# A change to a kernel

A Trainium2 kernel in raw Bass. Each change is traced through the code before it is run; then its result is given, and at the end why.

## The inputs

The reference program's inputs, by name, type and shape:

~~~text
x: float32 [64, 64, 128]
ctx_1024: float32 [64, 64, 128]
L0_attn_Wq: float32 [128, 64]
L0_attn_Wk: float32 [128, 16]
L0_attn_Wv: float32 [128, 32]
L0_attn_Wp: float32 [128, 128]
L0_attn_bp: float32 [128]
L0_xattn_igate_kernel: float32 [384, 8]
L0_xattn_igate_bias: float32 [8]
L0_xattn_fgate_kernel: float32 [384, 8]
L0_xattn_fgate_bias: float32 [8]
L0_xattn_outnorm_weight: float32 [8, 16]
L0_ffn_ternary_weight: int32 [128, 128]
L0_ffn_bias: float32 [128]
L0_ffn_act_scale: float32 []
L1_attn_Wqkv_w: float32 [384, 128]
L1_attn_Wqkv_b: float32 [384]
L1_attn_out_w: float32 [128, 128]
L1_attn_out_b: float32 [128]
L1_xattn_w_q: float32 [128, 128]
L1_xattn_b_q: float32 [128]
L1_xattn_w_k: float32 [128, 128]
L1_xattn_b_k: float32 [128]
L1_xattn_w_v: float32 [128, 128]
L1_xattn_b_v: float32 [128]
L1_xattn_w_o: float32 [128, 128]
L1_xattn_b_o: float32 [128]
L1_ffn_Wg: float32 [8, 128]
L1_ffn_W1: float32 [8, 341, 128]
L1_ffn_W2: float32 [8, 341, 128]
L1_ffn_W3: float32 [8, 128, 341]
~~~

## The kernel

This version passes the check below. Parts that the changes do not touch are left out, as marked.

~~~python
from contextlib import ExitStack
import concourse.bass as bass
from concourse import mybir
ALU = mybir.AluOpType
ACT = mybir.ActivationFunctionType
AX = mybir.AxisListType
F32 = mybir.dt.float32
BF16 = mybir.dt.bfloat16
U32 = mybir.dt.uint32
P = 128
SEQ = 64
TPC = 4
CW = TPC * P
NCH = 8
NT = NCH * TPC
ROWS = 4
HELD = 4
DH = 8
LN_EPS = 1e-5
ROUND = 12582912.0
# ... lines 21 to 31 left out
C_ID, C_MB, C_CUM, C_PV, C_SEL, C_DEL, C_RST, C_HALF, C_IOTA, C_ROW = 0, 128, 130, 258, 386, 642, 650, 778, 810, 818
C_HEAD = 818 + 64
# ... lines 34 to 36 left out
W_Q, W_CQ, W_K, W_CK, W_V, W_BV, W_O, W_BO, W_VC, W_N = 0, 128, 192, 320, 384, 512, 640, 768, 896, 1024
def need(eng, sem, value):
    if isinstance(value, int) and value <= 0:
        return
    eng.wait_ge(sem, value)
# ... lines 42 to 45 left out
class Chain:
    def __init__(self, eng, sem):
        self.eng, self.sem, self.base, self.n = eng, sem, 0, 0
    def at(self, base):
        self.base, self.n = base, 0
    def link(self, ins):
        ins.then_inc(self.sem, 1)
        self.n += 1
        self.eng.wait_ge(self.sem, self.base + self.n)
def over_chunks(eng, chain, lens, prologue, body, epilogue=None):
    first, each = lens
    prologue()
    body(0, 0, True)
    if chain:
        assert chain.n == first, (chain.n, first)
    for c in range(1, NCH):
        if chain:
            chain.at((c - 1) * each + first)
        body(c, c % 2, c < NCH - 1)
        if chain and c < NCH - 1:
            assert chain.n == each, (chain.n, each)
    if epilogue:
        epilogue()
# ... lines 69 to 74 left out
def is_first(c):
    return isinstance(c, int) and c == 0
class Stage:
    def __init__(self, name, reps, scale, mask, kv_ctx, first):
        self.name, self.reps, self.scale, self.mask, self.kv_ctx, self.first = name, reps, scale, mask, kv_ctx, first
STAGES = [Stage("a0", 1, 0.5, 1, False, True), Stage("a1", 3, 8 ** -0.5, 0, False, False), Stage("a2", 1, 8 ** -0.5, None, True, False)]
N_MID = NT
N_END = NT + 3 * NT + NT
N_LAST = N_END + 20
# ... lines 84 to 87 left out
    order = [(0, c, 0, t) for c in range(NCH) for t in range(TPC)]
# ... lines 89 to 97 left out
STEPS = steps_of()
# ... lines 99 to 101 left out
    si, c = divmod(gc, NCH)
# ... lines 103 to 107 left out
def items_of():
    at = {n: [] for n in range(N_LAST)}
# ... lines 110 to 122 left out
        for p, ph, g in plan:
            put(n + p, (ph, g))
    a, x = NCH, 2 * NCH
# ... lines 126 to 132 stand in the diff
        unit(n, [(0, "k", c), (2, "v", c), (3, "x", c), (4, "out", a + 2 * u - 1), (5, "q", c), (7, "k", c + 1), (8, "x", c + 1)])
        if u > 1:
            unit(n, [(1, "gl", old), (6, "gr", old)])
# ... lines 136 to 153 left out
def mix_of():
    order = []
    for seg, (lo, hi) in enumerate(SEGMENTS):
# ... lines 157 to 161 left out
MIX = mix_of()
def order_of(phase):
    return {g: k for k, (ph, g) in enumerate(item for item in MIX if item[0] == phase)}
X_ORD, OUT_ORD = order_of("x"), order_of("out")
# ... lines 166 to 169 left out
    for k in range(2 * TPC):
        SENDS.setdefault(min(n + 1 + k, N_LAST - 1), []).append((g, k))
# ... lines 172 to 177 stand in the diff
    out_t = out.rearrange("(n p) d -> p n d", p=P)
    with ExitStack() as stack:
        def sb(name, shape, dt=F32):
            return stack.enter_context(nc.sbuf_tensor(name, shape, dt))
        def sem(name):
            return stack.enter_context(nc.semaphore(name))
# ... lines 184 to 187 left out
        ffw = sb("ffw", [P, P + 1])
        fft = sb("fft", [P, P], mybir.dt.int32)
        fftf = sb("fftf", [P, P])
        ffT = sb("ffT", [P, P])
        scl = sb("scl", [P, 8])
# ... lines 193 to 196 left out
        xres = sb("xres", [P, NT, P])
        ctxT = sb("ctxT", [P, NT * P])
        xs = sb("xs", [P, 2, CW])
        xT = sb("xT", [P, 2, CW])
        early = sb("early", [P, 6 * CW])
        kd = early[:, 0:2 * CW].rearrange("p (u k) -> p u k", u=2)
        mkbd = early[:, 2 * CW:6 * CW].rearrange("p (u a k) -> p u a k", u=2, a=2)
        q = sb("q", [P, HELD, CW])
# ... lines 205 to 210 stand in the diff
        PT = sb("PT", [P, 3, 2 * CW])
        rec = sb("rec", [P, 2, P])
# ... lines 213 to 222 left out
        mv = sb("mv", [P, NT, 2])
        rstd = sb("rstd", [P, NT])
        psS = stack.enter_context(nc.psum_tensor("psS", [P, ROWS * CW], F32))
        psT = stack.enter_context(nc.psum_tensor("psT", [P, 2 * CW], F32))
        psV = stack.enter_context(nc.psum_tensor("psV", [P, CW], F32))
        psX = stack.enter_context(nc.psum_tensor("psX", [P, CW], F32))
        ident = cst[:, C_ID:C_ID + P]
        prob = [sS[:, i, 0:CW] for i in range(2)]
        probT = [PT[:, i, 0:CW] for i in range(2)]
        pair = [psS[:, i * 2 * CW:(i + 1) * 2 * CW] for i in range(2)]
# ... lines 233 to 270 left out
        gl, ge, gx = (by_expert(32 * k) for k in range(3))
# ... lines 272 to 285 left out
        shiftb = cols(776, NT)
# ... lines 287 to 292 left out
        w_first = sem("w_first")
        w_in = sem("w_in")
        zeroed = sem("zeroed")
        zeroed_rest = sem("zeroed_rest")
        scaled = sem("scaled")
        N_ZERO, N_REST = 2, 7
        w_scaled = sem("w_scaled")
# ... lines 300 to 306 stand in the diff
        A = {k: sem(f"a_{k}") for k in (
            "x_in0", "x_in1", "x_norm", "x_kept", "mix_full", "mix_free", "k_up",
            "score", "copied", "peak", "shifted", "turned", "prob", "ctx_full", "ctx_done", "stat", "rstd", "dve")}
        M = {k: sem(f"m_{k}") for k in (
            "x_norm", "x_kept", "mix_full", "mix_free", "k_spread0", "k_spread1", "gate_abs", "gate_exp", "gate_ln", "gate_lf",
# ... lines 312 to 318 stand in the diff
            "xt", "xt_up", "h1", "sil", "h2", "hid", "ht", "ht_up", "y", "y_up", "var", "rstd", "shift", "normed", "stored")}
        x_in = [sem(f"g_x_in{r}") for r in range(RING)]
        y_out = [sem(f"g_y_out{r}") for r in range(RING)]
        y_in = [sem(f"g_y_in{c}") for c in range(N_IN)]
# ... lines 323 to 326 left out
        def _(sp):
            for dst, src in ((cst, c32), (wts[0], attn_w[0]), (cmask, c16)):
                sp.dma_start(dst[:, :], src).then_inc(w_first, 16)
# ... lines 330 to 384 left out
        def _(g):
# ... lines 386 to 394 left out
            def rstd_of(c, stat, done):
                g.wait_ge(stat, c + 1)
                g.tensor_tensor(rstd[:, bass.ts(c, TPC)], mv[:, bass.ts(c, TPC), 1], cst[:, C_HALF:C_HALF + TPC],
                                ALU.pow).then_inc(done, 1)
# ... lines 399 to 405 stand in the diff
                    g.tensor_tensor(dst, src, spread(bias.unsqueeze(1), [P, TPC, P]), ALU.add).then_inc(s["x_kept"], 1)
            def later_weights():
                g.wait_ge(w_in, N_W)
                for i in (1, 2):
                    g.tensor_scalar(wts[i][:, W_K:W_V], wts[i][:, W_K:W_V], STAGES[i].scale, None, ALU.mult).then_inc(scaled, 1)
                g.tensor_tensor(mlw[:, 16:32], mlw[:, 16:32], mlw[:, 32:48], ALU.add).then_inc(scaled, 1)
                g.tensor_scalar(fftf[:, :], fft[:, :], -1.0, None, ALU.add).then_inc(tern_f, 1)
                g.wait_ge(tern_f, 1)
            def values_place():
                g.wait_ge(A["mix_full"], MIX["ctx", NCH - 1] + 1)
# ... lines 416 to 420 left out
            def keep_item(gc):
                si, c = divmod(gc, NCH)
# ... lines 423 to 436 left out
            def shift(n):
# ... lines 438 to 442 left out
            def attention(seg):
# ... lines 444 to 447 left out
                for n in range(lo, SLOTS[seg] + 1):
# ... lines 449 to 454 left out
                    if n < SLOTS[seg]:
                        for ph, gc in items_at(seg, n):
                            if ph == "x":
# ... lines 458 to 469 stand in the diff
                    if c == 0:
                        g.wait_ge(G["filled"], 16 * N_FILL)
                    g.wait_ge(G["pos"], c + 1)
                    g.wait_ge(G["meta"], c + 1)
                    g.wait_ge(G["x_kept"], c + 1)
# ... lines 475 to 478 left out
            def ml_finish(c, u):
                hb3 = tmp[:, u, :].rearrange("p (g d) -> p g d", g=32)
                h3 = tmp[:, u, :].rearrange("p (t d) -> p t d", t=TPC)
                g.wait_ge(M["var"], c + 1)
                chain.link(g.tensor_tensor(hrs, hvar, cst[:, C_HALF:C_HALF + 32], ALU.pow))
                chain.link(g.tensor_tensor(hb3, hb3, head(hrs), ALU.mult))
# ... lines 485 to 503 stand in the diff
                g.wait_ge(x_in[r], 16 * (b // RING + 1))
                g.wait_ge(G["y_up"], b + 1)
                g.indirect_dma_start(yg[:, :], bass.IndirectOffsetOnAxis(xb[:, b % XRING, P:P + 1].bitcast(U32), 0), yb[:, r, :], None,
# ... lines 507 to 510 left out
        def _(pe):
            pe.wait_ge(w_first, 48)
            def turn_chunk(src, bank=psX):
                for t in range(TPC):
                    mm = pe.transpose(bank[:, t * P:(t + 1) * P], src[:, t * P:(t + 1) * P], ident)
                return mm
# ... lines 517 to 524 left out
            def gate(ph, c):
# ... lines 526 to 529 left out
                elif ph == "gl":
                    if c == 0:
                        pe.wait_ge(w_in, N_W)
                    pe.wait_ge(A["mix_free"], MIX["gx", 2 * NCH + c] + 1)
                    for t in range(TPC):
                        mm = pe.matmul(psX[:, t * NEXP:(t + 1) * NEXP], gxT[:, t * P:(t + 1) * P], mog[:, :], start=True, stop=True)
                else:
# ... lines 537 to 540 left out
                    for t in range(TPC - 1):
                        n = TPC - 1 - t
# ... lines 543 to 548 stand in the diff
                need(pe, A["mix_free"], MIX[ph, gc])
                if ph in ("gx", "gl", "gr"):
                    gate(ph, c).then_inc(A["mix_full"], 1)
# ... lines 552 to 557 stand in the diff
                    else:
                        pe.wait_ge(A["x_norm"], X_ORD[gc] - NCH + 1)
                    mm = turn_chunk(xs[:, u, :])
                elif ph == "ctx":
                    pe.wait_ge(A[f"x_in{u}"], 32 * (c // 2 + 1))
                    mm = turn_chunk(ctx_raw[u])
                elif ph in ("k", "q"):
# ... lines 565 to 567 left out
                    src = ctx_of(c) if st.kv_ctx and ph == "k" else xT[:, u, :]
# ... lines 569 to 607 left out
            def turn(n):
                need(pe, A["prob"], n)
                for j in range(8):
                    if j % 4 == 0:
                        pe.wait_ge(A["shifted"], 2 * n + 1 + j // 4)
                    mm = pe.transpose(psT[:, j * P:(j + 1) * P], sS[:, n % 4, j * P:(j + 1) * P], ident)
                mm.then_inc(A["turned"], 1)
            def mix(n):
                si, c, r, t = STEPS[n]
# ... lines 617 to 622 stand in the diff
                    for o in range(2):
                        for i in range(ROWS):
                            j = 2 * i + o
                            pe.matmul(psV[32 * i:32 * (i + 1), b * SEQ:(b + 1) * SEQ], vbd[gc % HELD][:, 2 * t + b, j, :],
# ... lines 627 to 635 left out
            def attention(seg, extra=()):
# ... lines 637 to 639 left out
                for n in range(lo, SLOTS[seg]):
# ... lines 641 to 649 left out
                    for ph in (ML_AT.get(n, ()) if seg == 0 else ()):
                        ml_prepare(0, 0, ph)
                    for ph, gc in items_at(seg, n):
# ... lines 653 to 660 stand in the diff
                    pe.wait_ge(M["x_norm"], c + 1)
                    mm = turn_chunk(xs[:, u, :])
                elif ph == "v":
                    mm = values(ctx_of(c), cst[:, C_PV:C_PV + P])
                elif ph == "pre":
                    if is_first(c):
                        pe.wait_ge(scaled, 3)
                    for t in range(TPC):
                        o = psX[:, t * 16:(t + 1) * 16]
                        pe.matmul(o, xT[:, u, t * P:(t + 1) * P], mlw[:, 0:16], start=True, stop=False)
                        mm = pe.matmul(o, ctx_of(c)[:, t * P:(t + 1) * P], mlw[:, 16:32], start=False, stop=True)
                elif ph == "cum":
                    pe.wait_ge(M["gate_lf"], c + 1)
                    mm = pe.matmul(psX[:, 0:32], cst[:, C_CUM:C_CUM + P], lf.rearrange("p t g -> p (t g)"), start=True, stop=True)
                elif ph == "a":
                    mm = pe.transpose(psX[0:32, 0:P], agate, ident)
                else:
                    mm = pe.transpose(psX[:, 0:P], gT[:, P:2 * P], ident)
                mm.then_inc(M["mix_full"], 1)
            attention(0)
            def ml_score(c, u, t):
                n = c * TPC + t
                need(pe, M["prod"], n)
# ... lines 684 to 690 stand in the diff
                for b in range(2):
                    o = t * P + b * SEQ
# ... lines 693 to 698 left out
                for b in range(2):
                    pe.matmul(psT[b * SEQ:(b + 1) * SEQ, CW:2 * CW].rearrange("p (a k) -> p a k", a=8),
# ... lines 701 to 707 stand in the diff
            def ml_turn(n, t):
                pe.wait_ge(M["prod"], n + 1)
                need(pe, M["turned_out"], n)
# ... lines 711 to 719 left out
                mm.then_inc(M["ctx_full"], 1)
            def ml_body(c, u, more):
# ... lines 722 to 757 stand in the diff
            def b_turn(b):
                need(pe, G["xt_up"], b)
                pe.wait_ge(x_in[b % RING], 16 * (b // RING + 1))
                pe.transpose(psX[:, 0:P], xb[:, b % XRING, 0:P], ident).then_inc(G["xt"], 1)
# ... lines 762 to 795 left out
        def _(act):
            def item(ph, gc):
                si, c = divmod(gc, NCH)
                st, wt, u, w = STAGES[si], wts[si], X_ORD[gc] % 2, gc % HELD
                if ph == "gx":
                    act.wait_ge(A["mix_full"], MIX[ph, gc] + 1)
                    act.copy(gxT, psX[:, :]).then_inc(A["mix_free"], 1)
                    act.copy(pay[c % NPAY][:, 1, :, 0:P], pay[c % NPAY][:, 0, :, 0:P]).then_inc(G["x_kept"], 1)
                    return
                if ph == "gr":
# ... lines 806 to 816 stand in the diff
                            ins = act.activation(kbd[w][:, b, :], kd[:, u, :], ACT.Copy, scale=cst[:, C_HEAD + b:C_HEAD + b + 1])
                        ins.then_inc(A["k_up"], 1)
                        return
                act.wait_ge(A["mix_full"], MIX[ph, gc] + 1)
                if ph == "x":
                    ins = act.copy(xT[:, u, :], psX[:, :])
                elif ph == "ctx":
                    ins = act.copy(ctx_of(c), psX[:, :])
                elif ph == "v":
# ... lines 826 to 829 left out
                    src = psX[:, :].rearrange("p (b j d) -> p b j d", b=2 * TPC, j=8)
                    for h2 in range(2):
                        rows = slice(h2 * SEQ, (h2 + 1) * SEQ)
                        for o in range(2):
                            d0 = 16 * o + 8 * h2
                            ins = act.copy(vbd[w][rows, :, o::2, d0:d0 + 8], src[rows, :, o::2, :])
                elif ph == "k":
                    for b in range(4):
                        ins = act.activation(kbd[w][:, b, :], psX[:, :], ACT.Identity, bias=wt[:, W_CK + b:W_CK + b + 1],
                                             scale=cst[:, C_HEAD + b:C_HEAD + b + 1])
                else:
                    ins = act.activation(q[:, w, :], psX[:, :], ACT.Identity, bias=wt[:, W_CQ:W_CQ + 1])
# ... lines 842 to 850 left out
            def attention(seg):
# ... lines 852 to 854 left out
                for n in range(lo, SLOTS[seg]):
# ... lines 856 to 858 left out
                        exps(n - LAG_T)
                    for ph, gc in items_at(seg, n):
# ... lines 861 to 870 stand in the diff
                    act.activation(flog, fabs, ACT.Exp).then_inc(M["gate_exp"], 1)
                    act.wait_ge(M["gate_exp"], c + 1)
                    act.activation(flog, flog, ACT.Ln, bias=1.0).then_inc(M["gate_ln"], 1)
                elif ph == "m":
                    act.wait_ge(M["nm"], c + 1)
                    act.activation(enm[u], enm[u], ACT.Exp).then_inc(M["enm"], TPC)
# ... lines 877 to 891 left out
            def ml_body(c, u, more):
                for i in range(TPC):
# ... lines 894 to 896 left out
                    ml_decay(c, i)
                    behind(c, u, i, 1, TPC, lambda n, uu, k: ml_turned(n, k, is_first(c) and k < 2))
# ... lines 899 to 904 stand in the diff
            for b in range(NBLK + 1):
                if b < NBLK:
                    need(act, G["hid"], b - 1)
                    act.wait_ge(G["h1"], b + 1)
                    act.activation(sil[b % 2], pair[b % 2][:, 0:HID], ACT.Silu).then_inc(G["sil"], 1)
# ... lines 910 to 914 left out
            for c in range(NCH):
                act.wait_ge(G["shift"], c + 1)
                for t in range(TPC):
                    n = c * TPC + t
                    ins = act.activation(xres[:, n, :], xres[:, n, :], ACT.Identity, bias=shiftb[:, n:n + 1], scale=rstd[:, n:n + 1])
                ins.then_inc(G["normed"], 1)
        @block.vector
        def _(dve):
            dve.wait_ge(w_first, 48)
            dve.tensor_scalar(wts[0][:, W_K:W_V], wts[0][:, W_K:W_V], STAGES[0].scale, None, ALU.mult).then_inc(w_scaled, 1)
            def normalise(c, u, s, prev):
                dve.wait_ge(prev, c + 1)
                if not (isinstance(c, int) and c < 2):
                    dve.wait_ge(s["x_kept"], c - 1)
                for t in range(TPC):
                    n = c * TPC + t
                    ins = dve.tensor_scalar(xs[:, u, t * P:(t + 1) * P], xres[:, n, :], mv[:, n, 0:1],
                                            rstd[:, bass.ts(n, 1)], ALU.subtract, ALU.mult)
                ins.then_inc(s["x_norm"], 1)
            def moments(chain, c, done, eps=LN_EPS):
                alone(dve)
                for t in range(TPC):
                    ins = dve.bn_stats(stats[:, t, :], xres[:, c * TPC + t, :])
                chain.link(ins)
                alone(dve)
                for t in range(TPC):
                    ins = dve.bn_aggr(mvs[:, t, :], stats[:, t, :])
                chain.link(ins)
                dve.tensor_scalar(mv[:, bass.ts(c, TPC), 0], mvs[:, :, 0], 0.0, None, ALU.add)
                dve.tensor_scalar(mv[:, bass.ts(c, TPC), 1], mvs[:, :, 1], eps, None, ALU.add).then_inc(done, 1)
            def norm_item(gc):
                si, c = divmod(gc, NCH)
                k = X_ORD[gc]
                u = k % 2
                if si == 1:
                    dve.wait_ge(F["rstd"], c + 1)
                else:
                    dve.wait_ge(A["rstd"], OUT_ORD[gc - NCH] + 1)
                if c >= 2 or si == 2:
# ... lines 954 to 960 stand in the diff
                                            rstd[:, bass.ts(n, 1)], ALU.subtract, ALU.mult)
                ins.then_inc(A["x_norm"], 1)
            def item(ph, gc):
                si, c = divmod(gc, NCH)
                st, wt, u, w = STAGES[si], wts[si], X_ORD[gc] % 2, gc % HELD
                if ph == "gl":
# ... lines 967 to 972 stand in the diff
                    dve.tensor_tensor(xres[:, bass.ts(c, TPC), :], psX[:, :].rearrange("p (n d) -> p n d", n=TPC),
                                      xres[:, bass.ts(c, TPC), :], ALU.add).then_inc(A["mix_free"], 1)
                    dve.wait_ge(A["mix_free"], MIX[ph, gc] + 1)
                    moments(a_chain, c, A["stat"])
                elif ph == "bias":
                    dve.wait_ge(A["mix_full"], MIX[ph, gc] + 1)
                    dve.tensor_tensor(wt[:, W_BO:W_BO + P], wt[:, W_BO:W_BO + P], psX[:, 0:P], ALU.add).then_inc(A["mix_free"], 1)
                elif st.first and ph in ("k", "q"):
                    dve.wait_ge(A["mix_full"], MIX[ph, gc] + 1)
                    if ph == "k" and gc >= 2:
                        dve.wait_ge(A["k_up"], gc - 1)
                    dst, cc = (kd[:, u, :], W_CK) if ph == "k" else (q[:, w, :], W_CQ)
                    dve.tensor_tensor(dst.rearrange("p (b k) -> p b k", b=8), psX[:, :].rearrange("p (b k) -> p b k", b=8),
                                      spread(wt[:, cc:cc + SEQ].unsqueeze(1), [P, 8, SEQ]), ALU.add).then_inc(A["mix_free"], 1)
                elif si == 1 and ph == "v":
                    dve.wait_ge(A["mix_full"], MIX[ph, gc] + 1)
                    src = psX[:, :].rearrange("p (b j d) -> p b j d", b=2 * TPC, j=8)
                    for h2 in range(2):
                        rows = slice(h2 * SEQ, (h2 + 1) * SEQ)
                        bv = wt[rows, W_BV + h2 * SEQ:W_BV + (h2 + 1) * SEQ].rearrange("p (j d) -> p j d", j=8)
                        for o in range(2):
                            d0 = 16 * o + 8 * h2
                            ins = dve.tensor_tensor(vbd[w][rows, :, o::2, d0:d0 + 8], src[rows, :, o::2, :],
# ... lines 996 to 1001 stand in the diff
                return spread(a.unsqueeze(2), [P, TPC, NEXP])
            def first_of(dst, scores, top):
# ... lines 1004 to 1007 left out
            def top(c, u):
                if c == 0:
                    g_chain.link(dve.memset(runs[:, 0, :], 0.0))
                dve.wait_ge(A["mix_full"], MIX["gl", 2 * NCH + c] + 1)
                dve.tensor_copy(gl, psX[:, 0:32].rearrange("p (t g) -> p t g", t=TPC)).then_inc(A["mix_free"], 1)
                dve.wait_ge(A["mix_free"], MIX["gl", 2 * NCH + c] + 1)
# ... lines 1014 to 1051 left out
            def context(n):
                si, c, r, t = STEPS[n]
# ... lines 1054 to 1057 left out
            def attention(seg):
# ... lines 1059 to 1061 left out
                for n in range(lo, SLOTS[seg]):
# ... lines 1063 to 1066 left out
                    for ph, gc in items_at(seg, n):
                        item(ph, gc)
                    for ph, gc in (items_at(seg, n + 1) if n + 1 < SLOTS[seg] else ()):
                        if ph == "x" and seg:
# ... lines 1071 to 1076 stand in the diff
                                ml_prepare(0, 0, "norm")
                        for ph in ML_AT.get(n, ()):
                            ml_prepare(0, 0, ph)
                            if ph == "pre":
# ... lines 1081 to 1087 stand in the diff
                    dve.wait_ge(M["gate_ln"], c + 1)
                    dve.scalar_tensor_tensor(lf, pre[:, :, 8:16], 0.0, flog, ALU.min, ALU.subtract).then_inc(M["gate_lf"], 1)
# ... lines 1090 to 1096 stand in the diff
                        for b in range(2):
                            o = h2 * 32 + b * 16
                            ins = dve.tensor_copy(vm[rows, u, :, :, o:o + 16], src[rows, :, b, :, :])
                    ins.then_inc(M["mix_free"], 1)
                elif ph == "pre":
                    dve.tensor_tensor(pre, psX[:, 0:64].rearrange("p (t g) -> p t g", t=TPC),
                                      spread(mlw[:, 48:64].unsqueeze(1), [P, TPC, 16]), ALU.add).then_inc(M["mix_free"], 1)
                    dve.wait_ge(M["mix_free"], n + 1)
                    dve.scalar_tensor_tensor(fabs, pre[:, :, 8:16], -1.0, pre[:, :, 8:16], ALU.mult, ALU.min).then_inc(M["gate_abs"], 1)
                elif ph == "cum":
                    chain.link(dve.tensor_copy(cum, psX[:, 0:32]))
                    dve.tensor_tensor(agate.rearrange("p (t g) -> p t g", t=TPC), pre[:, :, 0:8],
                                      cum.rearrange("p (t g) -> p t g", t=TPC), ALU.subtract).then_inc(M["mix_free"], 1)
                elif ph == "a":
                    chain.link(dve.tensor_copy(aT, psX[0:32, 0:P]))
                    chain.link(dve.tensor_tensor_scan(MT, cst[0:32, C_RST:C_RST + P], aT, 0.0, ALU.add, ALU.max))
                    a4 = aT.rearrange("p (b k) -> p b k", b=2).unsqueeze(2)
                    d4 = cst[0:32, C_DEL:C_DEL + 8].unsqueeze(1).unsqueeze(3)
                    dve.tensor_tensor(abd[0:32, u, :, :, :], spread(a4, [32, 2, 8, SEQ]), spread(d4, [32, 2, 8, SEQ]),
                                      ALU.mult).then_inc(M["mix_free"], 1)
                else:
                    dve.tensor_scalar(negM[u], psX[:, 0:32].rearrange("p (t g) -> p t g", t=TPC), -1.0, None,
                                      ALU.mult).then_inc(M["mix_free"], 1)
                    dve.wait_ge(M["mix_free"], n + 1)
                    dve.tensor_tensor(enm[u], negM[u], cum.rearrange("p (t g) -> p t g", t=TPC), ALU.subtract)\
                       .then_inc(M["nm"], 1)
            attention(0)
            def ml_ctx(n, u, t):
# ... lines 1125 to 1135 left out
                for b in range(2):
# ... lines 1137 to 1139 left out
                    ins = dve.tensor_tensor(hb[rows, t, :, :].rearrange("p (j h) d -> p j h d", j=4), src,
                                            spread(rec, [SEQ, 4, 2, 16]), ALU.mult)
                ins.then_inc(M["ctx_done"], 1)
            def ml_heads(c, u):
# ... lines 1144 to 1151 left out
                dve.tensor_scalar(hvar, hvar, 1.0 / 16, 1e-6, ALU.mult, ALU.add).then_inc(M["var"], 1)
            ml_chain = chain
            def ml_moments(c):
                dve.wait_ge(M["summed"], c + 1)
                moments(ml_chain, c, M["stat"])
            def ml_body(c, u, more):
                for i in range(TPC):
                    if more and i == 0:
                        ml_prepare(c + 1, 1 - u, "norm")
                    n = c * TPC + i
# ... lines 1162 to 1174 stand in the diff
                        ml_heads(c - 1, 1 - u)
                    if i == 3 and not is_first(c):
                        ml_moments(c - 1)
            def ff_weights():
                dve.wait_ge(w_in, N_W)
                scale, finite = Chain(dve, scl_done), scl[:, 3:4]
                scale.link(dve.memset(scl[:, 1:3], 0.0))
                scale.link(dve.tensor_scalar(scl[:, 4:5], scl[:, 0:1], 1e-5, None, ALU.max))
                scale.link(dve.reciprocal(scl[:, 5:6], scl[:, 4:5]))
                scale.link(dve.tensor_scalar(scl[:, 6:7], scl[:, 4:5], FMAX, None, ALU.is_le))
                scale.link(dve.tensor_tensor(finite, scl[:, 0:1], scl[:, 0:1], ALU.is_equal))
                scale.link(dve.tensor_tensor(finite, finite, scl[:, 6:7], ALU.mult))
# ... lines 1187 to 1226 stand in the diff
            by_block = spread(blocks.unsqueeze(2), [P, NBLK, NEXP - 1])
            dve.wait_ge(G["total"], 1)
            chain.link(dve.tensor_scalar(nblk, psX[:, 64:64 + NEXP], 1.0 / P, (P - 1.0) / P - 0.5 + 0.5 / P, ALU.mult, ALU.add))
# ... lines 1230 to 1272 left out
                dve.scalar_tensor_tensor(shiftb[:, part], mv[:, part, 0], -1.0, rstd[:, part], ALU.mult, ALU.mult).then_inc(G["shift"], 1)
# ... lines 1274 to 1328 left out
    ffw = np.zeros((P, P + 1), f32)
# ... lines 1330 to 1385 left out
~~~

## The check

Each version is built for the chip and then run in the instruction-level simulator with its race detector on. The run must end, and the outputs must be finite and agree with the reference within bounds. A version can fail by a data race, a semaphore race, a deadlock, NaN or inf, wrong values, a read of memory that it has not written, or a refusal by the build. The simulator fills memory that was never written with NaN and refuses most reads of bytes that still belong to an earlier tile. The race detector takes semaphore waits and drains, with what follows from them, as order. Queue order serves between TensorE's matmuls and transposes, except in the row-tile case below; on another engine it does not order a compute instruction's write after an earlier compute instruction's read, whatever the distance. It also counts as data races, when nothing orders them, two engines on one PSUM bank and 32-partition quadrant, reads included; two matmuls from different row tiles of one tiling mode into one bank and quadrant; and two Pool instructions in which different Q7 cores both read or both write the same 16 partitions, the cores being counted from each operand's start partition. A wait on an engine's compute instruction covers its earlier compute instructions. Most reads of SBUF or PSUM bytes last written under another tensor's name are refused, padding included.

## Change 1, to the kernel above

~~~diff
--- before.py
+++ after.py
@@ -126,7 +126,8 @@
     n = N_MID
     unit(n, [(0, "x", a + 1), (0, "k", a + 1), (1, "v", a + 1), (2, "q", a + 1), (5, "bias", x),
              (6, "x", a + 2), (7, "k", a + 2), (8, "v", a + 2), (9, "q", a + 2),
-             (12, "x", a + 3), (13, "k", a + 3), (14, "v", a + 3), (15, "q", a + 3), (23, "out", a)])
+             (12, "x", a + 3), (13, "k", a + 3), (14, "v", a + 3), (15, "q", a + 3), (23, "out", a),
+             (3, "ft", a + 6), (4, "fo", a + 6), (10, "ft", a + 7), (11, "fo", a + 7)])
     n += 24
     for u in range(1, UNITS):
         new, c, old = a + 2 * u + 2, x + 2 * u - 2, x + 2 * u - 3
@@ -172,6 +173,26 @@
 MP = ["x", "pre", "cum", "a", "v", "m"]
 NP_ = len(MP)
 MSLOT = {(0, 1): "x", (1, 0): "pre", (2, 0): "cum", (2, 1): "a", (3, 0): "v", (3, 1): "m"}
+N_WOVEN = NCH - 2
+def shared_at(c, i, half):
+    what = []
+    if (i, half) == (0, 0):
+        what = [("tern", 0)] if c == 0 else [("fo", c - 3)] if c >= 3 else []
+    elif (i, half) == (1, 1) and c >= 2:
+        what = [("ft", c - 2)]
+    elif (i, half) == (2, 1) and c == NCH - 1:
+        what = [("fo", c - 2)]
+    if c + 1 < NCH and (i, half) in MSLOT:
+        what = what + [(MSLOT[i, half], c + 1)]
+    return what
+def shared_order():
+    order = [(ph, 0) for ph in MP]
+    for c in range(NCH):
+        for i in range(TPC):
+            for half in range(2):
+                order += shared_at(c, i, half)
+    return {item: k for k, item in enumerate(order)}
+MLI = shared_order()
 def decoder(nc, x_in, ctx_in, c32, c16, attn_w, ml_w, ffn_w, ffn_t, ffn_s, moe_c, moe_g, moe_w12, moe_w3, xg, yg, out):
     x_t = x_in.rearrange("(n p) d -> p n d", p=P)
     ctx_t = ctx_in.rearrange("(n p) d -> p n d", p=P)
@@ -205,6 +226,7 @@
         kv = sb("kv", [P, 2 * HELD * 4 * CW])
         held = [kv[:, k * 4 * CW:(k + 1) * 4 * CW] for k in (6, 7, 0, 1, 4, 5, 2, 3)]
         kbd = [held[w].rearrange("p (b k) -> p b k", b=4) for w in range(HELD)]
+        xf, qn = kbd[HELD - 1][:, 0, :], kbd[HELD - 1][:, 1, :]
         vbd = [held[HELD + w].rearrange("p (a j d) -> p a j d", a=2 * TPC, j=8) for w in range(HELD)]
         vm = sb("vm", [P, 2, TPC, 4, 66])
         sS = sb("sS", [P, 4, 2 * CW])
@@ -300,7 +322,6 @@
         scl_done = sem("scl_done")
         scl_up = sem("scl_up")
         tern_f = sem("tern_f")
-        tern_T = sem("tern_T")
         N_W = 16 * 9
         N_IN = 3
         N_FILL = NEXP * REGION // (4 * P)
@@ -312,7 +333,7 @@
             "score", "decay", "prod", "turned", "turned_out", "ctx_full", "ctx_done", "nm", "enm", "ones",
             "pool", "summed", "stat", "rstd", "dve", "var")}
         F = {k: sem(f"f_{k}") for k in (
-            "x_norm", "x_kept", "x_turned", "quant", "out", "taken", "stat", "rstd", "dve")}
+            "x_norm", "x_kept", "shift", "quant", "stat", "rstd", "dve")}
         G = {k: sem(f"g_{k}") for k in (
             "x_norm", "x_kept", "gap", "exp", "top", "total", "pos", "meta",
             "sent0", "sent1", "sent2", "filled", "w_in", "dve",
@@ -399,7 +420,7 @@
             def keep(c, u, s, bias):
                 g.wait_ge(s["x_norm"], c + 1)
                 dst = xres[:, bass.ts(c, TPC), :]
-                src = xs[:, u, :].rearrange("p (n d) -> p n d", n=TPC)
+                src = (xs[:, u, :] if bias is None else xf).rearrange("p (n d) -> p n d", n=TPC)
                 if bias is None:
                     g.tensor_copy(dst, src).then_inc(s["x_kept"], 1)
                 else:
@@ -458,12 +479,25 @@
                                 keep_item(gc)
                     for gc, k in (SENDS.get(n, ()) if seg else ()):
                         send(gc - 2 * NCH, k)
+                    if seg:
+                        last_ff(n - N_MID)
                     if n == 3:
                         later_weights()
                     if n == NT - 2:
                         values_place()
                     if seg == 0 and n == NT + 1:
                         keep(0, 0, M, None)
+            def last_ff(p):
+                if p == 2:
+                    keep(NCH - 2, None, F, ffw[:, 0:P])
+                elif p == 4:
+                    rstd_of(NCH - 1, M["stat"], M["rstd"])
+                elif p == 6:
+                    rstd_of(NCH - 2, F["stat"], F["rstd"])
+                elif p == 8:
+                    keep(NCH - 1, None, F, ffw[:, 0:P])
+                elif p == 13:
+                    rstd_of(NCH - 1, F["stat"], F["rstd"])
             def send(c, k):
                 w, (s, t) = c % NPAY, divmod(k, TPC)
                 if k == 0:
@@ -485,19 +519,22 @@
                 chain.link(g.tensor_tensor(h3, h3, spread(mlw[:, 64:64 + P].unsqueeze(1), [P, TPC, P]), ALU.mult))
                 g.wait_ge(M["x_kept"], c + 1)
                 g.tensor_tensor(xres[:, bass.ts(c, TPC), :], h3, xres[:, bass.ts(c, TPC), :], ALU.add).then_inc(M["summed"], 1)
-                rstd_of(c, M["stat"], M["rstd"])
             def ml_body(c, u, more):
                 if more:
                     keep(c + 1, 1 - u, M, None)
-                if not is_first(c):
+                if c >= 2:
+                    keep(c - 2, None, F, ffw[:, 0:P])
+                if c >= 1:
                     ml_finish(c - 1, 1 - u)
+                if c >= 3:
+                    rstd_of(c - 3, F["stat"], F["rstd"])
+                if c >= 1:
+                    rstd_of(c - 1, M["stat"], M["rstd"])
             over_chunks(g, chain, (0, 3), lambda: None,
                         ml_body)
-            def ff_body(c, u, more):
-                if more:
-                    keep(c + 1, 1 - u, F, ffw[:, 0:P])
-                rstd_of(c, F["stat"], F["rstd"])
-            over_chunks(g, None, (0, 0), lambda: [keep(0, 0, F, ffw[:, 0:P]), ml_finish(NCH - 1, 1)], ff_body)
+            rstd_of(NCH - 3, F["stat"], F["rstd"])
+            chain.at(3 * (NCH - 1))
+            ml_finish(NCH - 1, 1)
             attention(1)
             for b in range(NBLK):
                 r = b % RING
@@ -543,6 +580,14 @@
                         pe.matmul(o[:, t + 1:, :], ones, spread(picks[:, t, :].unsqueeze(1), [P, n, NEXP]), start=False, stop=False)
                     mm = pe.matmul(o, ones, spread(runs[:, c, :].unsqueeze(1), [P, TPC, NEXP]), start=False, stop=True)
                 return mm
+            def ff_item(ph, c):
+                if ph == "ft":
+                    pe.wait_ge(F["x_norm"], c + 1)
+                    return turn_chunk(xf)
+                pe.wait_ge(F["quant"], c + 1)
+                for t in range(TPC):
+                    mm = pe.matmul(psX[:, t * P:(t + 1) * P], qn[:, t * P:(t + 1) * P], ffT[:, :], start=True, stop=True)
+                return mm
             def item(ph, gc):
                 si, c = divmod(gc, NCH)
                 st, wt, u = STAGES[si], wts[si], X_ORD[gc] % 2
@@ -552,6 +597,11 @@
                     return
                 if (ph, gc) == ("out", NCH - 1):
                     pe.wait_ge(M["mix_free"], NP_)
+                if (ph, gc) == ("x", NCH):
+                    pe.wait_ge(M["mix_free"], len(MLI))
+                if ph in ("ft", "fo"):
+                    ff_item(ph, c).then_inc(A["mix_full"], 1)
+                    return
                 if ph == "x":
                     if st.first:
                         pe.wait_ge(A[f"x_in{u}"], 32 * (c // 2 + 1))
@@ -617,6 +667,8 @@
                 gc = si * NCH + c
                 pe.wait_ge(A["prob"], n + 1)
                 need(pe, A["ctx_done"], n)
+                if n == N_MID:
+                    pe.wait_ge(M["ctx_done"], NCH * TPC)
                 if r == 0 and t == 0:
                     pe.wait_ge(A["mix_free"], MIX["v", gc] + 1)
                 for b in range(2):
@@ -653,8 +705,14 @@
                         if ph == "out" and gc == NCH - 1:
                             item(ph, gc)
             def ml_prepare(c, u, ph):
-                n = c * NP_ + MP.index(ph)
-                need(pe, M["mix_free"], n)
+                need(pe, M["mix_free"], MLI[ph, c])
+                if ph == "tern":
+                    pe.wait_ge(tern_f, 1)
+                    pe.transpose(psX[:, 0:P], fftf[:, :], ident).then_inc(M["mix_full"], 1)
+                    return
+                if ph in ("ft", "fo"):
+                    ff_item(ph, c).then_inc(M["mix_full"], 1)
+                    return
                 if ph == "x":
                     if c == 0:
                         pe.wait_ge(A["mix_free"], MIX["out", NCH - 2] + 1)
@@ -684,7 +742,7 @@
                 if n == 0:
                     pe.wait_ge(A["copied"], N_MID)
                 if t == 0:
-                    pe.wait_ge(M["mix_free"], (c + 1) * NP_ - 2)
+                    pe.wait_ge(M["mix_free"], MLI["a", c] + 1)
                     pe.wait_ge(M[f"k_spread{u}"], of_parity(c, u, 128))
                 dec = psT[:, CW:2 * CW].rearrange("p (a k) -> p a k", a=8)
                 m = cmask[:, P + SEQ:P + 2 * SEQ]
@@ -701,7 +759,7 @@
                               cst[0:32, C_SEL + t * SEQ:C_SEL + (t + 1) * SEQ], abd[0:32, u, b, :, :], start=False, stop=False,
                               skip_group_check=True)
                 if t == 0:
-                    pe.wait_ge(M["mix_free"], (c + 1) * NP_)
+                    pe.wait_ge(M["mix_free"], MLI["m", c] + 1)
                 mm = pe.matmul(dec, ident, spread(negM[u][:, t, :].unsqueeze(2), [P, 8, SEQ]), start=False, stop=True,
                           skip_group_check=True)
                 mm.then_inc(M["score"], 1)
@@ -722,36 +780,17 @@
                 for i in range(TPC):
                     ml_score(c, u, i)
                     behind(c, u, i, 1, TPC, lambda n, uu, k: ml_turn(n, k))
-                    if more and (i, 0) in MSLOT:
-                        ml_prepare(c + 1, 1 - u, MSLOT[i, 0])
+                    for ph, cc in shared_at(c, i, 0):
+                        ml_prepare(cc, cc % 2, ph)
                     behind(c, u, i, 2, TPC, ml_mix)
-                    if more and (i, 1) in MSLOT:
-                        ml_prepare(c + 1, 1 - u, MSLOT[i, 1])
+                    for ph, cc in shared_at(c, i, 1):
+                        ml_prepare(cc, cc % 2, ph)
             def ml_epilogue():
                 n = NCH * TPC
                 ml_turn(n - 1, 3)
                 ml_mix(n - 2, 1, 2)
                 ml_mix(n - 1, 1, 3)
             over_chunks(pe, None, (0, 0), lambda: None, ml_body, ml_epilogue)
-            pe.wait_ge(tern_f, 1)
-            pe.wait_ge(M["mix_free"], NCH * NP_)
-            pe.transpose(psX[:, 0:P], fftf[:, :], ident).then_inc(tern_T, 1)
-            def ff_turn(c, u):
-                pe.wait_ge(F["x_norm"], c + 1)
-                if not (isinstance(c, int) and c < 2):
-                    pe.wait_ge(F["quant"], c - 1)
-                for t in range(TPC):
-                    mm = pe.transpose(pair[u][:, t * P:(t + 1) * P], xs[:, u, t * P:(t + 1) * P], ident)
-                mm.then_inc(F["x_turned"], 1)
-            def ff_body(c, u, more):
-                pe.wait_ge(F["quant"], c + 1)
-                need(pe, F["taken"], c)
-                for t in range(TPC):
-                    mm = pe.matmul(psV[:, t * P:(t + 1) * P], xT[:, u, t * P:(t + 1) * P], ffT[:, :], start=True, stop=True)
-                mm.then_inc(F["out"], 1)
-                if more:
-                    ff_turn(c + 1, 1 - u)
-            over_chunks(pe, None, (0, 0), lambda: ff_turn(0, 0), ff_body)
             attention(1)
             pe.wait_ge(A["mix_free"], len(MIX))
             pe.matmul(psX[:, 64:64 + NEXP], moc[:, M_ONE:M_ONE + P], runs[:, NCH, :], start=True, stop=True).then_inc(G["total"], 1)
@@ -806,11 +845,14 @@
                     act.wait_ge(G["gap"], c + 1)
                     act.activation(gap[c % 2], gap[c % 2], ACT.Exp).then_inc(G["exp"], 1)
                     return
-                if ph in ("out", "bias", "gl") or st.first and ph == "q" or si == 1 and ph == "v":
+                if ph in ("out", "bias", "gl", "ft", "fo") or st.first and ph == "q" or si == 1 and ph == "v":
                     return
                 if ph == "k":
                     if gc >= HELD:
                         act.wait_ge(A["score"], LAST[before_in_slot(gc)] + 1)
+                    if gc == NCH + HELD - 1:
+                        act.wait_ge(A["mix_full"], MIX["fo", 2 * NCH - 1] + 1)
+                        act.wait_ge(F["x_kept"], NCH)
                     if st.first:
                         act.wait_ge(A["mix_free"], MIX[ph, gc] + 1)
                         for b in range(4):
@@ -861,10 +903,20 @@
                         item(ph, gc)
                     for ph in (ML_AT.get(n, ()) if seg == 0 else ()):
                         ml_prepare(0, 0, ph)
+                    if seg and n - N_MID in (1, 7):
+                        ff_norm(NCH - 2 + (n - N_MID == 7))
+            def ff_norm(c):
+                act.wait_ge(F["shift"], c + 1)
+                need(act, F["x_kept"], c)
+                need(act, F["quant"], c)
+                for t in range(TPC):
+                    n = c * TPC + t
+                    ins = act.activation(xf[:, t * P:(t + 1) * P], xres[:, n, :], ACT.Identity, bias=shiftb[:, n:n + 1],
+                                         scale=rstd[:, n:n + 1])
+                ins.then_inc(F["x_norm"], 1)
             def ml_prepare(c, u, ph):
-                n = c * NP_ + MP.index(ph)
                 if ph == "x":
-                    act.wait_ge(M["mix_full"], n + 1)
+                    act.wait_ge(M["mix_full"], MLI[ph, c] + 1)
                     act.copy(xT[:, u, :], psX[:, :]).then_inc(M["mix_free"], 1)
                 elif ph == "pre":
                     act.wait_ge(M["gate_abs"], c + 1)
@@ -899,6 +951,8 @@
                     for ph in (("x",), ("pre",), (), ("m",))[i]:
                         if more:
                             ml_prepare(c + 1, 1 - u, ph)
+                    if i == 0 and c >= 2:
+                        ff_norm(c - 2)
             over_chunks(act, None, (0, 0), lambda: None, ml_body,
                         lambda: ml_turned(NCH * TPC - 1, 3, False))
             attention(1)
@@ -954,7 +1008,8 @@
                     dve.wait_ge(A["x_kept"], k - 1)
                     dve.wait_ge(A["mix_full"], MIX["x", X_AT[k - 2]] + 1)
                 else:
-                    dve.wait_ge(F["x_kept"], NCH - 1 + c)
+                    dve.wait_ge(M["x_kept"], NCH - 1 + c)
+                    dve.wait_ge(M["mix_full"], MLI["x", NCH - 2 + c] + 1)
                 for t in range(TPC):
                     n = c * TPC + t
                     ins = dve.tensor_scalar(xs[:, u, t * P:(t + 1) * P], xres[:, n, :], mv[:, n, 0:1],
@@ -967,6 +1022,15 @@
                     top(c, c % 2)
                 elif ph == "gr":
                     ranks(c, c % 2)
+                elif ph == "ft":
+                    dve.wait_ge(A["mix_full"], MIX[ph, gc] + 1)
+                    ff_scale(c, A["mix_free"])
+                    ff_clip(c, A["mix_free"], MIX[ph, gc] + 1)
+                elif ph == "fo":
+                    dve.wait_ge(A["mix_full"], MIX[ph, gc] + 1)
+                    ff_add(c, A["mix_free"])
+                    dve.wait_ge(A["mix_free"], MIX[ph, gc] + 1)
+                    moments(f_chain, c, F["stat"])
                 elif ph == "out":
                     dve.wait_ge(A["x_kept"], X_ORD[gc] + 1)
                     dve.wait_ge(A["mix_full"], MIX[ph, gc] + 1)
@@ -996,6 +1060,21 @@
                                                     spread(bv[:, o::2, :].unsqueeze(1), [SEQ, 2 * TPC, 4, DH]), ALU.add)
                     ins.then_inc(A["mix_free"], 1)
             a_chain = Chain(dve, A["dve"])
+            f_chain = Chain(dve, F["dve"])
+            def ff_shift(c):
+                part = bass.ts(c, TPC)
+                dve.wait_ge(M["rstd"], c + 1)
+                dve.scalar_tensor_tensor(shiftb[:, part], mv[:, part, 0], -1.0, rstd[:, part], ALU.mult, ALU.mult).then_inc(F["shift"], 1)
+            def ff_scale(c, free):
+                dve.tensor_scalar(qn, psX[:, :], scl[:, 2:3], ROUND, ALU.mult, ALU.add).then_inc(free, 1)
+            def ff_clip(c, free, value):
+                dve.wait_ge(free, value)
+                f_chain.link(dve.tensor_scalar(qn, qn, -ROUND, 127.0, ALU.add, ALU.min))
+                dve.tensor_scalar(qn, qn, -127.0, scl[:, 1:2], ALU.max, ALU.mult).then_inc(F["quant"], 1)
+            def ff_add(c, free):
+                dve.wait_ge(F["x_kept"], c + 1)
+                dve.tensor_tensor(xres[:, bass.ts(c, TPC), :], psX[:, :].rearrange("p (n d) -> p n d", n=TPC),
+                                  xres[:, bass.ts(c, TPC), :], ALU.add).then_inc(free, 1)
             g_chain = Chain(dve, G["dve"])
             iota = spread(cst[:, C_IOTA:C_IOTA + 8].unsqueeze(1), [P, TPC, NEXP])
             def each(a):
@@ -1071,6 +1150,12 @@
                             norm_item(gc)
                         elif ph == "gx":
                             g_norm(gc - 2 * NCH)
+                    if n == N_MID and seg:
+                        ff_shift(NCH - 2)
+                    elif n == N_MID + 2 and seg:
+                        ml_moments(NCH - 1)
+                    elif n == N_MID + 6:
+                        ff_shift(NCH - 1)
                     if seg == 0:
                         for ph in ML_AT.get(n + 1, ()):
                             if ph == "x":
@@ -1081,7 +1166,7 @@
                                 ml_prepare(0, 0, "lf")
             chain = Chain(dve, M["dve"])
             def ml_prepare(c, u, ph):
-                n = c * NP_ + MP.index(ph) if ph in MP else None
+                n = MLI.get((ph, c))
                 if ph == "norm":
                     normalise(c, u, M, A["rstd"])
                 if ph == "lf":
@@ -1090,7 +1175,13 @@
                 if ph in ("norm", "lf", "x"):
                     return
                 dve.wait_ge(M["mix_full"], n + 1)
-                if ph == "v":
+                if ph == "tern":
+                    ff_weights()
+                elif ph == "ft":
+                    ff_scale(c, M["mix_free"])
+                elif ph == "fo":
+                    ff_add(c, M["mix_free"])
+                elif ph == "v":
                     src = psX[:, :].rearrange("p (t b j d) -> p t b j d", t=TPC, b=2, j=4)
                     for h2 in range(2):
                         rows = slice(h2 * SEQ, (h2 + 1) * SEQ)
@@ -1162,13 +1253,27 @@
                     dve.wait_ge(M["decay"], n + 1)
                     p4 = prob[i % 2].rearrange("p (i k) -> p i k", i=ROWS)
                     dve.scalar_tensor_tensor(p4, sS_bank[:, :, 0:P], 0.25, p4, ALU.mult, ALU.mult).then_inc(M["prod"], 1)
-                    if more and (i, 0) in MSLOT:
-                        ml_prepare(c + 1, 1 - u, MSLOT[i, 0])
-                    if more and i == 3:
-                        ml_prepare(c + 1, 1 - u, MSLOT[i, 1])
+                    for ph, cc in shared_at(c, i, 0):
+                        ml_prepare(cc, cc % 2, ph)
+                    if i == 3:
+                        for ph, cc in shared_at(c, i, 1):
+                            ml_prepare(cc, cc % 2, ph)
+                    if i == 2 and c >= 2:
+                        ff_clip(c - 2, M["mix_free"], MLI["ft", c - 2] + 1)
+                    if i == 0 and c >= 2:
+                        ff_shift(c - 2)
                     behind(c, u, i, 2, TPC, ml_ctx)
-                    if more and i < 3 and (i, 1) in MSLOT:
-                        ml_prepare(c + 1, 1 - u, MSLOT[i, 1])
+                    if i < 3:
+                        for ph, cc in shared_at(c, i, 1):
+                            ml_prepare(cc, cc % 2, ph)
+                    if i == 0 and c >= 3:
+                        dve.wait_ge(M["mix_free"], MLI["fo", c - 3] + 1)
+                        moments(f_chain, c - 3, F["stat"])
+                    if i == 3 and c == NCH - 1:
+                        dve.wait_ge(M["mix_free"], MLI["fo", c - 2] + 1)
+                        moments(f_chain, c - 2, F["stat"])
+                    if c == NCH - 1 and i >= 2:
+                        norm_item(NCH + i - 2)
                     if more and i == 1:
                         ml_prepare(c + 1, 1 - u, "lf")
                     if i == 1 and not is_first(c):
@@ -1187,40 +1292,12 @@
                 scale.link(dve.copy_predicated(scl[:, 1:2], finite.bitcast(U32), scl[:, 4:5]))
                 dve.copy_predicated(scl[:, 2:3], finite.bitcast(U32), scl[:, 5:6]).then_inc(scl_up, 1)
                 dve.wait_ge(scl_up, 1)
-                dve.wait_ge(tern_T, 1)
-                dve.tensor_copy(ffT[:, :], psX[:, 0:P])
+                dve.tensor_copy(ffT[:, :], psX[:, 0:P]).then_inc(M["mix_free"], 1)
             def ml_epilogue():
                 ml_ctx(NCH * TPC - 2, 1, 2)
                 ml_ctx(NCH * TPC - 1, 1, 3)
                 ml_heads(NCH - 1, 1)
-                ff_weights()
-            over_chunks(dve, chain, (3 + 3 + 8, 3 + 16 + 5 + 2),
-                        lambda: None,
-                        ml_body, ml_epilogue)
-            chain = Chain(dve, F["dve"])
-            def ff_quantise(c, u):
-                dve.wait_ge(F["x_turned"], c + 1)
-                qn = xT[:, u, :]
-                chain.link(dve.tensor_scalar(qn, pair[u][:, 0:CW], scl[:, 2:3], ROUND, ALU.mult, ALU.add))
-                chain.link(dve.tensor_scalar(qn, qn, -ROUND, 127.0, ALU.add, ALU.min))
-                dve.tensor_scalar(xT[:, u, :], qn, -127.0, scl[:, 1:2], ALU.max, ALU.mult).then_inc(F["quant"], 1)
-            def ff_body(c, u, more):
-                if more:
-                    normalise(c + 1, 1 - u, F, M["rstd"])
-                else:
-                    norm_item(NCH)
-                dve.wait_ge(F["x_kept"], c + 1)
-                dve.wait_ge(F["out"], c + 1)
-                dve.tensor_tensor(xres[:, bass.ts(c, TPC), :], psV[:, :].rearrange("p (n d) -> p n d", n=TPC),
-                                  xres[:, bass.ts(c, TPC), :], ALU.add).then_inc(F["taken"], 1)
-                dve.wait_ge(F["taken"], c + 1)
-                moments(chain, c, F["stat"])
-                if more:
-                    ff_quantise(c + 1, 1 - u)
-                if is_first(c):
-                    ml_moments(NCH - 1)
-            over_chunks(dve, chain, (2 + 2 + 2, 2 + 2), lambda: [normalise(0, 0, F, M["rstd"]), ff_quantise(0, 0)], ff_body)
-            norm_item(NCH + 1)
+            over_chunks(dve, None, (0, 0), lambda: None, ml_body, ml_epilogue)
             attention(1)
             chain = g_chain
             blocks = moc[:, M_BLK:M_BLK + NBLK]
~~~

### Trace

1. Hunks in order:
   - The mid unit gains `ft`/`fo` items for chunks 6 and 7, on psX and A mix_full/mix_free.
   - `shared_at`, `shared_order` and `MLI` define one psX order for the ML phase, which includes `tern`, `ft` and `fo`.
   - `xf`, `qn` are views of `kbd[3]`. `tern_T` and F `x_turned`, `out`, `taken` go, and F `shift` comes.
   - Pool: `keep` reads `xf`, `last_ff` is added, and `ml_body` is reordered.
   - PE: `ff_item`, a wait at `("x", NCH)`, a wait at mix 32, `ml_prepare` indexed by MLI, and the FF loop removed.
   - ACT: `ff_norm` and waits before k 11.
   - DVE: the `ff_*` helpers, `norm_item` waits, a woven body, `tern` inside the ML phase, and the FF loop removed.

2. MLI counts. The first six entries are chunk 0's (0..5), and `("tern", 0)` is 6. Seven later chunks give 42 entries, `ft` 0..5 gives 6 and `fo` 0..5 gives 6, so the total is 61. Old and new thresholds for chunk 0 agree: `MLI["a",0]+1` = 4 and `MLI["m",0]+1` = 6.

3. Pool chain: c = 0 makes no links and each later body makes 3. Body 7 has base 18 and ends at 21. `chain.at(3 * (NCH - 1))` is 21, and `ml_finish` adds three. On DVE, `chain` is never rebased, so `base + n` stays the running total. `f_chain` is likewise cumulative. These counts close.

4. Does the woven pipeline deadlock? Take body c = 3.
   - DVE i = 0 does `fo` 0, whose `F["x_kept"] >= 1` comes from Pool body 2. It then does `ff_shift(1)`, which needs M rstd 2 from Pool body 2, then `moments(0)`.
   - ACT `ff_norm(1)` needs shift 2, x_kept 1 and quant 1, the last from `ff_clip(0)` in body 2.
   - PE does `ft` 1 at (1,1), and DVE clips at i = 2.
   - Pool does `keep(1)`, `ml_finish(2)`, `rstd_of(0)` and `rstd_of(2)`.
   - In body 7, `ft` 5 is at (1,1), the clip is at i = 2 before half 1, then `fo` 5, then moments at i = 3. No cycle is found.

5. Segment 1.
   - DVE slot 0 does shift 6 and ACT slot 1 does norm 6. Pool slot 2 does keep 6, and `ft`/`fo` stand at 3/4.
   - ml_moments(7) is at slot 2, Pool rstd at 4, shift 7 at 6, norm 7 at 7, keep at 8, and `ft`/`fo` at 10/11.
   - The branch `elif n == N_MID + 6` has no `seg` test. SLOTS is left out, so nothing is concluded from it.

6. `xf`/`qn` bytes. ACT rewrites `xf` after `need(act, F["quant"], c)`, which follows PE's `ft` of the earlier chunk, and after `need(act, F["x_kept"], c)`. DVE rewrites `qn` only after mix_full of `ft`, which PE issues after the earlier `fo`. K item 11 (w = 3) waits for `fo` 15 and for x_kept 8. These are ordered.

7. Removed FF loop: what held PE back from psS, psT and psV? `ml_turn(31)` waits `M["prod"]` 32, so DVE's reads for the scores are over. psV gets `pe.wait_ge(M["ctx_done"], NCH * TPC)`. For psT the `ml_mix` wait lines are left out. xs slots 0 and 1 are guarded by M x_kept 7 and 8 and by M mix_full of x 6 and 7.

8. psX at the start of the ML phase. The last A item of segment 0 on PE is `("out", NCH-1)`, run after the ML_AT pieces. It waits `pe.wait_ge(M["mix_free"], NP_)` (value 6) and writes psX. DVE then reads psX in `dve.tensor_tensor(xres[...], psX[...], ..., ALU.add).then_inc(A["mix_free"], 1)`. Who next writes psX, and does it wait for that read?

9. Before the change the next writer was ML `x` of chunk 1 at (0,1). It waits `M["x_norm"], c + 1` = 2. DVE raises that in `normalise(1)`, issued in body 0 after all of `attention(0)`, so the wait covers the `out` 7 read. That cover was indirect: M mix_free does not count A items.

10. After the change `shared_at(0, 0, 0)` returns `("tern", 0)`, which comes before `x` 1. PE runs `need(pe, M["mix_free"], 6)`, then `pe.wait_ge(tern_f, 1)`, then `pe.transpose(psX[:, 0:P], fftf[:, :], ident)`. M mix_free was already 6 before `out` 7 was issued. `tern_f` comes from Pool's `later_weights` at slot 3. Neither depends on DVE's `out` 7 read.

11. Does something earlier on PE supply the order?
    - `ml_score(0, 0, 0)` precedes `tern`. It does `need(M["prod"], 0)`, which is no wait.
    - `A["copied"], N_MID` counts the 32 softmax steps, which come before context 31 and therefore before `out` 7.
    - The two M mix_free waits, 4 and 6, are already satisfied.
    - `M["k_spread0"]` counts the key spreading. Its issuer is left out, and no printed line ties it to `out` 7.
    - `behind(...)` for c = 0, i = 0 has no earlier tile.
    - The wait on A mix_free past `out` 7 appears only in segment 1, through `need(pe, A["mix_free"], MIX[ph, gc])`.
    - ML `x` has a special wait for c == 0, but only to `MIX["out", NCH - 2] + 1`.

12. So PE's transpose writes psX columns 0:128 of all partitions while DVE's read of psX 0:512 for chunk 7 may be outstanding. PE queue order orders the two PE writes, not DVE's read. The Trainium skill's PSUM page says TensorE writing and VectorE reading one bank and quadrant at once is a collision with no arbitration. The bytes overlap as well. DVE's `mix_full` wait before its `tern` work protects only its later copy, not PE's write.

13. Remaining places. `ff_weights` links use `scl_done`, and the ffT copy raises M mix_free, so `fo` sees ffT. The first psX write of segment 1 waits for all 61. `shiftb` is a view made by `cols`, whose base is left out, so its overlap with ML buffers cannot be judged. The operands of `ff_norm` and `ff_scale` are legal: fp32, with PSUM read by DVE only.

14. Weighing: counts, slots and progress appear sound. The one place without an ordering line is `tern` against DVE's read for `out` 7, right at the start of the ML phase and met before any woven FF work. A happens-before detector should report it even if timing separates the accesses. The residual doubt is the left-out issuer of `k_spread0` and the unseen lines of `ml_score`. The forecast is a data race on psX.

Verdict before the run: it fails with a data race (chance of passing: 24 in 100).

### Result

The version failed with a data race.

~~~text
PsumBankConflict: PSUM bank conflict (core 0): PE WRITE(psX) and the earlier DVE READ(psX) both use PSUM bank 7, partitions 0-31, and nothing orders them: the earlier instruction is DVE instruction #223 and engine PE is only synchronized with DVE instructions through #222.
Prior Instruction I-20079 : DVE TensorTensor wait:S[a_mix_full]>=48 out=[dt.float32@xres_set+3584:[[4096, 128], [1, 512]]] in=[dt.float32@psX_set:[[512, 128], [1, 512]], dt.float32@xres_set+3584:[[4096, 128], [1, 512]]] op=AluOpType.add  update:S[a_mix_free]++1
Current Instruction I-4780 :  PE Matmult wait:S[tern_f]>=1 out=[dt.float32@psX_set:[[512, 128], [1, 128]]] in=[dt.float32@cst_set:[[886, 128], [1, 128]], dt.float32@fftf_set:[[128, 128], [1, 128]]] start_tensor_calc=True stop_tensor_calc=True is_transpose=True tile_size=(128, 128) tile_position=(0, 0)  update:S[m_mix_full]++1
~~~

## Trying a fix

Steps 8 to 12 found this: DVE #223, waiting for a_mix_full>=48, is the `out` 7 read, and I-4780 is `tern`'s transpose, waiting for tern_f>=1. PE needs DVE's `A["mix_free"]` increment for `("out", NCH - 1)` before writing; `tern` is the first psX write after `out` 7.

~~~diff
--- before.py
+++ after.py
@@ -708,4 +708,5 @@
                 need(pe, M["mix_free"], MLI[ph, c])
                 if ph == "tern":
+                    pe.wait_ge(A["mix_free"], MIX["out", NCH - 1] + 1)
                     pe.wait_ge(tern_f, 1)
                     pe.transpose(psX[:, 0:P], fftf[:, :], ident).then_inc(M["mix_full"], 1)
~~~

DVE attaches the awaited increment to the very read that was reported, so all later psX writes of the phase follow it in PE order. DVE reaches that read inside `attention(0)` without needing `tern`, so no cycle arises, and no count changes. Segment 1 already waits for `len(MLI)`. The risk is a second fault hidden behind this early one, above all in the woven phase: the bytes of `shiftb`, or the left-out waits for psT and the held buffers. Chance of passing: 66 in 100.

The patched version passed the check.

The pass confirms that the missing order was between `tern` and the `out` 7 read; it leaves timing open, and the patched version was not run on a chip. The added wait cures the fault: its count is completed by that read, and the woven order stays whole. PE gives up only the freedom to start `tern` and what follows it before DVE's add ends. No other printed place needs the same wait.

## Why change 1 failed

The deciding rule is in the Trainium skill's PSUM page: the chip does not arbitrate a TensorE write against a VectorE read in one bank and quadrant. Before the change, a wait for `M["x_norm"]` at 2, a count reached after `attention(0)`, stood before the next psX write, and the old `tern` transpose came after the whole ML phase. An overlap on a chip would raise an error and could spoil the read; no chip run shows it.

The trace in hindsight. The verdict before the run was right, and by the true cause. Steps 8 to 12 decided it: step 10 found that both waits of `tern` are independent of the `out` 7 read, and step 9 named the lost cover through `M["x_norm"]`. Recounted: 6 + 1 + 42 + 6 + 6 = 61, and `MLI["tern", 0]` is 6.

Step 11 left `k_spread0` open because its issuer is not printed; the message shows that it gives no cover for this read. Steps 5, 7 and 13 rested on left-out lines for SLOTS, the `ml_mix` waits and the base of `shiftb`. The message says nothing of them; the patched version keeps those lines and passes the simulator's check, which settles nothing for a chip.

To carry over. When a new item becomes the first writer of a shared PSUM bank after a phase change, check that a wait, direct or through other waits, orders it after the last accesses by other engines to the same bank and quadrants. A counter of the new phase need not cover them, and the old first writer may have been covered only through a wait on its input.
